# A change to a kernel

A Trainium2 kernel in raw Bass. Each change is traced through the code before it is run; then its result is given, and at the end why.

## The inputs

From the reference program:

~~~python
kernel_name = 'mk_xattn_ffn_d2_seqx_r4_5eabf1'
~~~

The reference program's inputs, by name, type and shape:

~~~text
x: float32 [16, 256, 256]
ctx_1024: float32 [16, 256, 256]
mask_1x1xSxS2_if1: int32 [1, 1, 256, 256]
L0_xattn_Wq: float32 [256, 256]
L0_xattn_bq: float32 [256]
L0_xattn_Wk: float32 [256, 256]
L0_xattn_bk: float32 [256]
L0_xattn_Wv: float32 [256, 256]
L0_xattn_bv: float32 [256]
L0_xattn_Wo: float32 [256, 256]
L0_xattn_bo: float32 [256]
L0_ffn_router_w: float32 [256, 16]
L0_ffn_router_b: float32 [16]
L0_ffn_gate_up_proj: float32 [16, 256, 512]
L0_ffn_gate_up_bias: float32 [16, 512]
L0_ffn_down_proj: float32 [16, 256, 256]
L0_ffn_down_bias: float32 [16, 256]
L1_xattn_Wq: float32 [256, 256]
L1_xattn_bq: float32 [256]
L1_xattn_Wk: float32 [256, 256]
L1_xattn_bk: float32 [256]
L1_xattn_Wv: float32 [256, 256]
L1_xattn_bv: float32 [256]
L1_xattn_Wo: float32 [256, 256]
L1_xattn_bo: float32 [256]
L1_ffn_w_gate: int32 [768, 256]
L1_ffn_w_up: int32 [768, 256]
L1_ffn_w_down: int32 [256, 768]
~~~

## The kernel

This version passes the check below. Parts that the changes do not touch are left out, as marked.

~~~python
from contextlib import ExitStack
import numpy as np
import concourse.bass as bass
from concourse import mybir
ALU = mybir.AluOpType
ACT = mybir.ActivationFunctionType
F32 = mybir.dt.float32
F32R = mybir.dt.float32r
F16 = mybir.dt.float16
BF16 = mybir.dt.bfloat16
I32 = mybir.dt.int32
U32 = mybir.dt.uint32
AX_X = mybir.AxisListType.X
P = 128
D = 256
KC = D // P
TOKENS = 4096
H = 16
E = 16
DH = D // H
UNIT = 256
UNITS = TOKENS // UNIT
QT = UNIT // P
EPS = 1e-5
MSTEP = 32768.0
MASKED = 65280.0 * MSTEP
# ... lines 27 to 34 stand in the diff
        @block.gpsimd
        def _(pool):
            for s in sems:
                pool.sem_clear(s)
def attention(nc, tag, x_in, x_out, ctx_t, w, masks, query_rows, key_rows, when, rows=None):
    with ExitStack() as ctx:
        def sb(name, shape, dt=F32):
            return ctx.enter_context(nc.sbuf_tensor(f"{tag}_{name}", shape, dt))
        adding = rows is not None
        K = 4
        kinds = query_rows is not None
# ... lines 46 to 53 left out
        ps_t = ctx.enter_context(nc.psum_tensor(f"{tag}_ps_t", [P, 2, QT, UNIT], F32))
# ... lines 55 to 61 left out
        wo = sb("wo", [P, 2, 4, D], F32R)
# ... lines 63 to 72 left out
        if adding:
            y_rows, slots_view, weights_view = rows
            slots = sb("slots", [P, UNITS * QT, K], U32)
            wts = sb("wts", [P, UNITS * QT, K])
            slot = sb("slot", [P, QT, K], U32)
            picked = sb("picked", [P, QT, K, D])
            tables_loaded = sem("tables_loaded"); slot_set = sem("slot_set"); picked_up = sem("picked_up"); added = sem("added")
        xin = sb("xin", [P, 2, QT, D])
# ... lines 81 to 86 left out
        v1 = sb("v1", [P, 2, QT, H, 32])
        stats = sb("stats", [P, QT, 6])
        mv = sb("mv", [P, QT, 2])
        rstd = sb("rstd", [P, QT])
        xn = sb("xn", [P, QT, D])
        xhi = sb("xhi", [P, KC, UNIT], F32R)
        xlo = sb("xlo", [P, KC, UNIT], F32R)
# ... lines 94 to 103 left out
        x_loaded = [sem("x_loaded0"), sem("x_loaded1")]
        ctx_loaded = [sem("ctx_loaded0"), sem("ctx_loaded1")]
        w_loaded = [sem(f"w_loaded{n}") for n in range(4)]
# ... lines 107 to 111 left out
        apart = sem("apart")
        scale = DH ** -0.5
        weights = [(w[name], dst, w_raw[:, 2 * n:2 * n + (4 if name == "wo" else 2)], scale if name == "wq" else 1.0)
                   for n, (name, dst) in enumerate((("wq", wq), ("wk", wk), ("wv", wv), ("wo", wo)))]
        def load_unit(sp, u, b):
            for q, view in enumerate(x_in(u)):
                sp.dma_start(xin[:, b, q], view).then_inc(x_loaded[b], 16)
            sp.dma_start(cin[:, b], ctx_t(u)).then_inc(ctx_loaded[b], 16)
        with nc.Block() as block:
            @block.sync
            def _(sp):
                for n, (src, dst, raw, by) in enumerate(weights):
                    sp.dma_start(raw, src).then_inc(w_loaded[n], 16)
# ... lines 125 to 130 left out
                if adding:
                    for n in range(8):
                        sp.dma_start(slots[16 * n:16 * n + 16], slots_view(n)).then_inc(tables_loaded, 16)
                        sp.dma_start(wts[16 * n:16 * n + 16], weights_view(n)).then_inc(tables_loaded, 16)
# ... lines 135 to 143 left out
            def _(act):
                for n, (src, dst, raw, by) in enumerate(weights):
                    act.wait_ge(w_loaded[n], 16)
                    nc.scalar.activation(dst[:, 0], raw, ACT.Copy, scale=by).then_inc(w_high, 1)
            @block.gpsimd
            def _(pool):
                nc.gpsimd.memset(ident[:], 0.0).then_inc(gp, 1)
                nc.gpsimd.memset(ident16[:], 0.0).then_inc(gp, 1)
                nc.gpsimd.memset(v1[:], 1.0).then_inc(gp, 1)
# ... lines 153 to 158 left out
            def _(dve):
# ... lines 160 to 165 left out
                nc.vector.tensor_scalar(bq[:], bq[:], DH ** -0.5, None, ALU.mult)
                if masks:
                    nc.vector.tensor_scalar(mbias[:], mraw[:], 0.0, -MASKED, ALU.is_equal, ALU.mult)
        c1 = CREDIT
        stats_done = sem("stats_done"); mv_done = sem("mv_done"); rs1 = sem("rs1"); rstd_done = sem("rstd_done")
        xn_done = sem("xn_done"); xt_done = sem("xt_done"); xhi_done = sem("xhi_done"); xlo_done = sem("xlo_done")
        chi_done = sem("chi_done"); clo_done = sem("clo_done"); xbo_done = sem("xbo_done")
        q_done = sem("q_done"); k_done = sem("k_done"); v_done = sem("v_done")
        qh_done = sem("qh_done"); ql_done = sem("ql_done"); kh_done = sem("kh_done"); kl_done = sem("kl_done")
        v1_done = sem("v1_done"); qs_stacked = sem("qs_stacked"); ks_stacked = sem("ks_stacked")
        s_done = sem("s_done"); max_done = sem("max_done"); mtr_done = sem("mtr_done"); mh_done = sem("mh_done")
        ml_done = sem("ml_done"); m_stacked = sem("m_stacked")
        st_done = sem("st_done"); exp_done = sem("exp_done"); pv_done = sem("pv_done")
        rec_done = sem("rec_done"); recs_done = sem("recs_done"); an_done = sem("an_done")
        ahi_done = sem("ahi_done"); alo_done = sem("alo_done"); alo3_done = sem("alo3_done"); wo_done = sem("wo_done"); y_done = sem("y_done")
# ... lines 181 to 189 stand in the diff
            def peeled(u):
                step(u, u % 2, 0 <= u < UNITS, 0 <= u + 1 < UNITS, u + 2 < UNITS, 0 <= u - 1)
            for u in range(-2, 2):
                peeled(u)
            with eng.Fori(1, (UNITS - ahead) // 2) as r:
                for b in range(2):
                    step(r * 2 + b, b, True, True, True, True)
            for u in range(UNITS - ahead, UNITS + 1):
                peeled(u)
        def start(eng, sems):
            for s in sems:
                eng.sem_inc(s, CREDIT)
        with nc.Block() as block:
            @block.sync
            def _(sp):
                def load(u, b):
                    sp.wait_ge(xn_done, c1 + 2 * (u - 1))
                    sp.wait_ge(xbo_done, c1 + u - 1)
                    sp.sem_inc(apart, 1)
                    sp.wait_ge(clo_done, c1 + u - 1)
                    sp.sem_inc(apart, 1)
                    load_unit(sp, u, b)
                def step(u, b, t, s, p, o):
# ... lines 213 to 216 left out
                    if p:
                        if t:
                            sp.wait_ge(st_done, c1 + 16 * u + 16)
                            sp.sem_inc(apart, 1)
                        for n in (0, 2, 1):
                            sp.wait_ge(ql_done if n == 1 else qh_done, c1 + u + 3)
                            sp.dma_start(qs[32 * n:32 * n + 32, b].rearrange("d (j m) t -> d j (m t)", m=2),
                                         nat[:, n % 2].rearrange("p m t -> p (m t)")).then_inc(qs_stacked, 16)
                        for n in (0, 1, 2):
                            sp.wait_ge(kl_done if n == 2 else kh_done, c1 + u + 3)
# ... lines 227 to 239 left out
                for b in range(2):
                    sp.sem_inc(stored[b], 16)
                run_units(sp, step, 4)
                for b in range(2):
                    sp.wait_ge(stored[b], 16 + 32 * (UNITS // 2))
            @block.gpsimd
            def _(pool):
                start(pool, counters["pool"])
                def pick(q):
                    for k in range(K):
                        nc.gpsimd.indirect_dma_start(picked[:, q, k], None, y_rows,
                                                     bass.IndirectOffsetOnAxis(ap=slot[:, q, k:k + 1], axis=0)).then_inc(picked_up, 16)
                def step(u, b, t, s, p, o):
                    def part_low(g):
                        pool.wait_ge(ahi_done, c1 + 4 * u + g + 1)
                        nc.gpsimd.tensor_tensor(alo[:, g], an[:, g % 2], ahi[:, g].bitcast(F32), ALU.subtract).then_inc(alo_done, 1)
                    def residual():
                        if adding:
                            pool.wait_ge(added, c1 + 8 * (u + 2))
                        pool.wait_ge(y_done, c1 + u)
                        pool.wait_ge(x_loaded[1 - b], (u + b) * 16 + 32)
                        for q in range(QT):
                            last = nc.gpsimd.tensor_tensor(xbo[:, 1 - b, q], xin[:, 1 - b, q], bo[:], ALU.add)
                        last.then_inc(xbo_done, 1)
# ... lines 264 to 267 left out
                            part_low(g)
                        return
                    n = u + 2
                    pool.wait_ge(mv_done, c1 + 2 * n + 2)
                    pool.wait_ge(xn_done, c1 + 2 * n)
                    pool.sem_inc(apart, 1)
# ... lines 274 to 285 stand in the diff
                    nc.gpsimd.tensor_copy(chi[:, b], cin[:, b]).then_inc(chi_done, 1)
                    pool.wait_ge(chi_done, c1 + n + 1)
                    nc.gpsimd.tensor_tensor(clo[:, b], cin[:, b], chi[:, b].bitcast(F32), ALU.subtract).then_inc(clo_done, 1)
                    if s:
                        residual()
                    for g in range(3):
                        if adding and g < QT and (not isinstance(u, int) or n + 1 < UNITS):
                            if g == 0:
                                pool.wait_ge(slot_set, c1 + n + 2)
                                pool.wait_ge(added, c1 + 8 * (n + 1))
                                pool.sem_inc(apart, 1)
# ... lines 297 to 305 left out
            def _(act):
                start(act, counters["act"])
                def step(u, b, t, s, p, o):
                    def exps(h):
                        act.wait_ge(st_done, c1 + 16 * u + h + 1)
                        act.wait_ge(pv_done, c1 + 4 * u + h // 4 - 1)
                        nc.scalar.activation(pt[:, h % 8], ps_t[:, h % 2, :, 0:span], ACT.Exp).then_inc(exp_done, 1)
                    def part_high(g):
                        act.wait_ge(an_done, c1 + 4 * u + g + 1)
                        act.wait_ge(wo_done, c1 + u)
                        nc.scalar.copy(ahi[:, g], an[:, g % 2]).then_inc(ahi_done, 1)
# ... lines 317 to 324 left out
                    for step_h in range(H + LAG):
                        if t and step_h < H:
                            exps(step_h)
                        if p and step_h == when["xhi"]:
                            act.wait_ge(xt_done, c1 + u + 3)
                            act.wait_ge(q_done, c1 + u + 2)
                            nc.scalar.copy(xhi[:], ps_a[:]).then_inc(xhi_done, 1)
# ... lines 332 to 337 left out
                    if s:
# ... lines 339 to 341 left out
                        nc.scalar.activation(mt[:, 0, :], ps_a[0:H, 0, :], ACT.Copy, scale=1.0 / MSTEP).then_inc(mh_done, 1)
# ... lines 343 to 347 left out
            def _(dve):
                start(dve, counters["dve"])
                def set_slots(n):
                    nc.vector.tensor_copy(slot[:], slots[:, bass.ds(n * QT, QT)]).then_inc(slot_set, 1)
# ... lines 352 to 354 left out
                def step(u, b, t, s, p, o):
# ... lines 356 to 361 left out
                    def spread(g):
                        dve.wait_ge(rec_done, c1 + 8 * u + 2 * g + 2)
                        dve.wait_ge(an_done, c1 + 4 * u + g)
                        dve.sem_inc(apart, 1)
                        nc.vector.stream_shuffle(recs[:], rec[:], [16 + i % 16 for i in range(32)]).then_inc(recs_done, 1)
                    def weigh(g):
                        dve.wait_ge(recs_done, c1 + 4 * u + g + 1)
                        dve.wait_ge(ahi_done, c1 + 4 * u + g - 1)
                        if g < 2:
                            dve.wait_ge(alo_done, c1 + 3 * u)
                            dve.wait_ge(alo3_done, c1 + u)
                        else:
                            dve.wait_ge(alo_done, c1 + 3 * u + g - 1)
                        nc.vector.tensor_tensor(an[:, g % 2], ps_o[:, g % 2, g // 2], recs[:], ALU.mult).then_inc(an_done, 1)
                    def project_low(part, hi_done, ps, bias, stacked, lo_done):
                        dve.wait_ge(hi_done, c1 + n + 1)
                        if s or t:
                            dve.wait_ge(stacked, (48 if stacked is qs_stacked else 96) * n)
                        for m in range(2):
                            last = nc.vector.scalar_tensor_tensor(nat[:, part, m], ps[:, m], bias[:, m:m + 1],
                                                                  nat[:, part - 1, m], ALU.add, ALU.subtract)
                        last.then_inc(lo_done, 1)
                    for step_h in range(H + LAG):
                        h = step_h - LAG
                        if s and h >= 0:
# ... lines 387 to 389 left out
                            nc.vector.reduce_max(mx[:, :, 8 * (h % 2) + h // 2], ps_s[:, h % 2, :, 0:span], AX_X).then_inc(max_done, 1)
                        if s and step_h == when["v1"]:
                            dve.wait_ge(v_done, c1 + u + 2)
                            dve.wait_ge(pv_done, c1 + 4 * u)
                            for q in range(QT):
                                last = nc.vector.tensor_tensor(v1[:, 1 - b, q, :, 0:DH],
# ... lines 396 to 415 stand in the diff
                                dve.wait_ge(stats_done, c1 + 2 * n + 1 + q)
# ... lines 417 to 422 stand in the diff
                            nc.vector.tensor_tensor(xlo[:], ps_a[:], xhi[:].bitcast(F32), ALU.subtract).then_inc(xlo_done, 1)
                        if p and step_h == when["ql"]:
                            project_low(1, qh_done, ps_a, bq, qs_stacked, ql_done)
                        if p and step_h == when["kl"]:
                            project_low(3, kh_done, ps_b, bk, ks_stacked, kl_done)
                        if t and step_h >= 6:
                            g = (step_h - 6) // 4
                            if step_h % 4 == 2:
                                invert(g, 0)
                            elif step_h % 4 == 3:
                                invert(g, 1)
                            elif step_h % 4 == 0:
# ... lines 435 to 437 left out
                        if o and step_h == when["y"]:
                            dve.wait_ge(wo_done, c1 + u)
                            dve.wait_ge(xbo_done, c1 + u)
                            dve.wait_ge(stored[1 - b], (u - 2 + b) * 16 + 16)
                            nc.vector.tensor_tensor(yout[:, 1 - b], ps_a[:], xbo[:, 1 - b], ALU.add).then_inc(y_done, 1)
                    if s:
# ... lines 444 to 446 left out
                        nc.vector.scalar_tensor_tensor(mt[:, 1, :], ps_a[0:H, 0, :], 1.0 / MSTEP, mt[:, 0, :],
                                                       ALU.mult, ALU.subtract).then_inc(ml_done, 1)
                    if t:
# ... lines 450 to 454 left out
                        nc.vector.tensor_tensor(alo[:, 3], an[:, 1], ahi[:, 3].bitcast(F32), ALU.subtract).then_inc(alo3_done, 1)
                run_units(dve, step, 4)
            @block.tensor
            def _(pe):
# ... lines 459 to 464 left out
                def step(u, b, t, s, p, o):
# ... lines 466 to 480 left out
                    for step_h in range(H + LAG):
# ... lines 482 to 525 left out
                        if p and step_h == when["xT"]:
                            pe.wait_ge(xn_done, c1 + 2 * n + 2)
                            pe.wait_ge(y_done, c1 + u)
                            pe.wait_ge(ml_done, c1 + u + 1)
# ... lines 530 to 532 left out
                            last.then_inc(xt_done, 1)
                        if p and step_h == when["q"]:
                            pe.wait_ge(xlo_done, c1 + n + 1)
# ... lines 536 to 539 left out
                        if p and step_h == when["k"]:
                            pe.wait_ge(clo_done, c1 + n + 1)
                            pe.wait_ge(v1_done, c1 + n)
# ... lines 543 to 546 left out
                    if s:
                        pe.wait_ge(max_done, c1 + 16 * (u + 1) + 16)
                        pe.wait_ge(ql_done, c1 + n + 1 if p else c1 + n)
# ... lines 550 to 553 left out
                    if p:
                        pe.wait_ge(kl_done, c1 + n + 1)
# ... lines 556 to 561 left out
def routed_experts(nc, x_in, w, y_dram, slots_dram, weights_dram):
    T = TOKENS // P
    C = 4
    CH = T // C
    K = 4
    R = SLOT_ROWS
    NH = TILES * (R // P)
    WS = 64.0
    LIMIT = 7.0
    ALPHA = 1.702
    with ExitStack() as ctx:
        def sb(name, shape, dt=F32):
            return ctx.enter_context(nc.sbuf_tensor(f"ex_{name}", shape, dt))
        def sem(name):
            return ctx.enter_context(nc.semaphore(f"ex_{name}"))
        rows_dram = nc.dram_tensor("moe_rows", [TOKENS, 2 * D], F16, kind="Internal").ap()
        gu_hi = sb("gu_hi", [P, E, KC, 2 * D], F16); gu_lo = sb("gu_lo", [P, E, KC, 2 * D], F16)
        dn_hi = sb("dn_hi", [P, E, KC, D], F16); dn_lo = sb("dn_lo", [P, E, KC, D], F16)
        g_bias = sb("g_bias", [P, E, 4]); d_bias = sb("d_bias", [E, D])
        bias_rows = sb("bias_rows", [P, E, D], F16); two_rows = sb("two_rows", [P, P], F16)
        wts = sb("wts", [P, T, K]); pos = sb("pos", [P, T, K], U32)
        token = sb("token", [P, NH], U32)
        expert = sb("expert", [1, TILES], U32)
        ident = sb("ident", [P, P]); ident16 = sb("ident16", [P, P], F16)
        apart = sem("apart")
        with ExitStack() as rctx:
            def rt(name, shape, dt=F32):
                return rctx.enter_context(nc.sbuf_tensor(f"rt_{name}", shape, dt))
            def rsem(name):
                return rctx.enter_context(nc.semaphore(f"rt_{name}"))
            ps_x = rctx.enter_context(nc.psum_tensor("rt_ps_x", [P, KC, C * P], F32))
# ... lines 593 to 599 stand in the diff
            half_iota = rt("half_iota", [P, NH], F16); tile_iota = rt("tile_iota", [1, TILES])
            token_id = rt("token_id", [P, T]); carry = rt("carry", [P, E, T]); one_e = rt("one_e", [P, E])
            xin = rt("xin", [P, 2, C, D]); xn = rt("xn", [P, 2, C, D]); xh = rt("xh", [P, 2, C, 2, D], F16)
            stats = rt("stats", [P, C, 6]); mv = rt("mv", [P, C, 2]); rstd = rt("rstd", [P, C])
            xt = rt("xt", [P, KC, C * P])
# ... lines 605 to 611 stand in the diff
            xt_done = rsem("xt_done"); xt_copied = rsem("xt_copied"); lg_done = rsem("lg_done"); lg_added = rsem("lg_added")
            bias_hi = rt("bias_hi", [E, D], F16); bias_lo = rt("bias_lo", [E, D], F16)
            bias_split = rsem("bias_split"); rows_set = rsem("rows_set"); bias_set = rsem("bias_set"); rows_zero = rsem("rows_zero"); placed = rsem("placed"); tables_stored = rsem("tables_stored")
            w_hi = rsem("w_hi"); w_lo = rsem("w_lo"); chosen = rsem("chosen"); max_done = rsem("max_done"); index_done = rsem("index_done")
            def chunks(eng, step):
                with eng.Fori(0, CH // 2 - 1) as r:
                    for b in range(2):
                        step(r * 2 + b, r, b, True)
                for b in range(2):
                    step(CH - 2 + b, CH // 2 - 1, b, False)
            with nc.Block() as block:
                @block.sync
                def _(sp):
                    sp.dma_start(rw[:], w["router_w"].rearrange("(c p) n -> p c n", p=P)).then_inc(loaded, 16)
                    sp.dma_start(rb[:], w["router_b"].partition_broadcast(P)).then_inc(loaded, 16)
                    sp.dma_start(g_bias[:].rearrange("p e f -> p (e f)"), w["gu_bias"]).then_inc(loaded, 16)
                    sp.dma_start(d_bias[:], w["d_bias"]).then_inc(loaded, 16)
                    def load(u, b):
                        sp.dma_start(xin[:, b], x_in[bass.ds(u * C * P, C * P), :].rearrange("(q p) d -> p q d", p=P)).then_inc(x_loaded[b], 16)
                    def load_weights(e, b):
                        sp.dma_start(raw[:, b, 0:KC], w["gate_up"][bass.ds(e * D, D), :].rearrange("(c p) n -> p c n", p=P)).then_inc(w_loaded[b], 16)
                        sp.dma_start(raw[:, b, KC].rearrange("p (c n) -> p c n", c=KC),
# ... lines 634 to 640 stand in the diff
                        sp.dma_start(bias_rows[row:row + 1].rearrange("p e d -> p (e d)"), half_of[:]).then_inc(bias_set, 16)
                    def step(u, r, b, more):
# ... lines 643 to 652 stand in the diff
                        sp.sem_inc(apart, 1)
                        sp.dma_start(rows_dram[bass.ds(u * C * P, C * P), :].rearrange("(q p) d -> p q d", p=P),
                                     xh[:, b].rearrange("p q a d -> p q (a d)")).then_inc(h_stored[b], 16)
                    chunks(sp, step)
                    for b in range(2):
                        sp.wait_ge(h_stored[b], 16 * (CH // 2 + 1))
                    sp.wait_ge(bias_set, 32)
                @block.gpsimd
                def _(pool):
# ... lines 662 to 665 left out
                    nc.gpsimd.iota(iota[:], [[1, E]], base=0, channel_multiplier=0, allow_small_or_imprecise_dtypes=True).then_inc(gp, 1)
                    nc.gpsimd.iota(fills[:], [[R, E]], base=0, channel_multiplier=0, allow_small_or_imprecise_dtypes=True).then_inc(gp, 1)
                    nc.gpsimd.iota(row_iota[:], [[1, P]], base=0, channel_multiplier=0, allow_small_or_imprecise_dtypes=True).then_inc(gp, 1)
                    nc.gpsimd.iota(half_iota[:], [[1, NH]], base=0, channel_multiplier=0, allow_small_or_imprecise_dtypes=True).then_inc(gp, 1)
# ... lines 670 to 678 left out
                    def step(u, r, b, more):
                        pool.wait_ge(mv_done, u * C + C)
                        pool.sem_inc(apart, 1)
                        nc.gpsimd.tensor_scalar(rstd[:], mv[:, :, 1], EPS, None, ALU.add).then_inc(var_done, 1)
                        pool.wait_ge(var_done, u + 1)
                        nc.gpsimd.tensor_tensor(rstd[:], rstd[:], half[:], ALU.pow).then_inc(rstd_done, 1)
                        pool.wait_ge(hi_done, u + 1)
                        nc.gpsimd.tensor_tensor(xh[:, b, :, 1], xn[:, b], xh[:, b, :, 0], ALU.subtract).then_inc(lo_done, 1)
                    pool.sem_inc(lo_done, CREDIT)
                    chunks(pool, step)
                @block.vector
                def _(dve):
                    dve.wait_ge(gp, 17)
                    dve.wait_ge(loaded, 64)
                    nc.vector.tensor_scalar(g_bias[:], g_bias[:], WS, None, ALU.mult).then_inc(chosen, 1)
                    dve.wait_ge(chosen, 1)
                    nc.vector.tensor_scalar(g_bias[:, :, 2:4], g_bias[:, :, 2:4], WS, None, ALU.add)
                    nc.vector.tensor_scalar(bias_hi[:], d_bias[:], WS, None, ALU.mult).then_inc(bias_split, 1)
                    dve.wait_ge(bias_split, 1)
                    nc.vector.scalar_tensor_tensor(bias_lo[:], d_bias[:], WS, bias_hi[:], ALU.mult, ALU.subtract).then_inc(bias_split, 1)
# ... lines 699 to 701 left out
                    dve.sem_inc(lg_added, CREDIT)
                    def choose(u, b):
                        dve.wait_ge(lg_done, CREDIT + u + 1)
                        nc.vector.tensor_tensor(logits[:], ps_l[:, b, 0:C * E].rearrange("p (q e) -> p q e", e=E),
                                                rb[:].unsqueeze(1).to_broadcast([P, C, E]), ALU.add).then_inc(lg_added, 1)
                        dve.wait_ge(lg_added, CREDIT + u + 1)
                        dve.sem_inc(apart, 1)
                        for q in range(C):
                            nc.vector.max(high[:, q], logits[:, q]).then_inc(max_done, 1)
                        dve.wait_ge(max_done, u * C + C)
                        dve.sem_inc(apart, 1)
                        for q in range(C):
                            nc.vector.max_index(where[:, q], high[:, q], logits[:, q]).then_inc(index_done, 1)
                        nc.vector.tensor_copy(best[:, bass.ds(u * C, C)], high[:, :, 0:K]).then_inc(chosen, 1)
                        dve.wait_ge(index_done, u * C + C)
                        nc.vector.tensor_copy(whichf[:, bass.ds(u * C, C)], where[:, :, 0:K]).then_inc(chosen, 1)
                    def step(u, r, b, prev):
                        dve.wait_ge(x_loaded[b], r * 16 + 16)
                        dve.sem_inc(apart, 1)
                        for q in range(C):
                            nc.vector.bn_stats(stats[:, q], xin[:, b, q]).then_inc(stats_done, 1)
                        dve.wait_ge(stats_done, u * C + C)
# ... lines 724 to 736 stand in the diff
                        for q in range(C):
# ... lines 738 to 743 stand in the diff
                        step(r * 2, r, 0, r * 2 - 1)
                        step(r * 2 + 1, r, 1, r * 2)
                    choose(CH - 1, 1)
# ... lines 747 to 762 stand in the diff
                    nc.scalar.copy(xh[0:1, 0, 0, 0, 0:E], rb[0:1])
                    chunks(act, step)
                @block.tensor
                def _(pe):
                    def step(u, r, b, more):
                        pe.wait_ge(xn_done, u * C + C)
                        for q in range(C):
                            for c in range(KC):
                                last = nc.tensor.transpose(ps_x[:, c, q * P:q * P + P], xn[:, b, q, c * P:c * P + P], ident[:])
                        last.then_inc(xt_done, 1)
                        pe.wait_ge(xt_copied, u + 1)
                        pe.wait_ge(lg_added, CREDIT + u - 1)
                        for q in range(C):
                            for c in range(KC):
                                last = nc.tensor.matmul(ps_l[:, b, q * E:q * E + E], xt[:, c, q * P:q * P + P], rw[:, c], start=c == 0, stop=c == KC - 1)
# ... lines 778 to 780 left out
                    for s in (xt_done, lg_done):
                        pe.sem_inc(s, CREDIT)
                    chunks(pe, step)
            ex = rt("ex", [P, T, K]); total = rt("total", [P, T])
            hot = rt("hot", [P, T, K, E]); prod = rt("prod", [P, T, K, E]); took = rt("took", [P, T, E], BF16)
            sums = rt("sums", [P, T, E]); upto = rt("upto", [P, E, T]); rank = rt("rank", [P, T, E])
            over = rt("over", [P, E, E]); tiles = rt("tiles", [P, E]); end = rt("end", [P, E]); first = rt("first", [P, E])
# ... lines 788 to 794 stand in the diff
                @block.sync
                def _(sp):
                    sp.wait_ge(placed, 1)
                    sp.dma_start(slots_dram.rearrange("(t p) k -> p t k", p=P), pos[:]).then_inc(tables_stored, 16)
                    sp.dma_start(weights_dram.rearrange("(t p) k -> p t k", p=P), wts[:]).then_inc(tables_stored, 16)
                    sp.wait_ge(tables_stored, 32)
                @block.vector
                def _(dve):
# ... lines 803 to 808 left out
                    nc.vector.tensor_tensor(ex[:], best[:, :, 0:K], best[:, :, 0:1].to_broadcast([P, T, K]), ALU.subtract).then_inc(ex_done, 1)
# ... lines 810 to 825 left out
                    then(nc.vector.tensor_tensor_scan(end[:], one_e[:], tiles[:], 0.0, ALU.mult, ALU.add))
                    then(nc.vector.tensor_tensor(first[:], end[:], tiles[:], ALU.subtract))
                    then(nc.vector.tensor_scalar(first[:], first[:], float(R), None, ALU.mult))
                    then(nc.vector.tensor_tensor(rank[:], upto[:].rearrange("p e t -> p t e"), sums[:], ALU.subtract))
                    then(nc.vector.tensor_tensor(rank[:], rank[:], ps_r[:, 1].rearrange("p (t e) -> p t e", e=E), ALU.add))
                    then(nc.vector.tensor_tensor(rank[:], rank[:], first[:].unsqueeze(1).to_broadcast([P, T, E]), ALU.add))
                    then(nc.vector.tensor_tensor(prod[:], hot[:], rank[:].unsqueeze(2).to_broadcast([P, T, K, E]), ALU.mult))
                    then(nc.vector.reduce_sum(posf[:], prod[:], axis=AX_X))
                    nc.vector.tensor_copy(pos[:], posf[:]).then_inc(placed, 1)
                    dve.wait_ge(placed, 1)
                    then(nc.vector.tensor_scalar(lane[:], pos[:], P - 1, None, ALU.bitwise_and))
                    nc.vector.tensor_copy(lanef[:], lane[:]).then_inc(lanef_done, 1)
                    dve.wait_ge(lanef_done, 1)
# ... lines 839 to 847 stand in the diff
                            nc.vector.tensor_scalar(at_group[:, s, k], half_iota[:], groupf[:, t, k:k + 1], token_id[:, t:t + 1],
                                                    ALU.is_equal, ALU.mult).then_inc(groups_done, 1)
                    then(nc.vector.tensor_tensor(past[:], end[0:1].unsqueeze(1).to_broadcast([1, TILES, E]),
                                                 tile_iota[:].unsqueeze(2).to_broadcast([1, TILES, E]), ALU.is_le))
                    then(nc.vector.reduce_sum(owner[:], past[:], axis=AX_X))
                    nc.vector.tensor_scalar(expert[:], owner[:], float(E - 1), None, ALU.min)
                    dve.wait_ge(inverted, 1)
                    then(nc.vector.tensor_scalar(tokenf[:], ps_t[:, 0:NH], float(TOKENS // 2), None, ALU.add))
                    nc.vector.tensor_copy(token[:], tokenf[:])
                @block.gpsimd
# ... lines 858 to 867 stand in the diff
                    nc.scalar.activation(ex[:], ex[:], ACT.Exp).then_inc(ex_done, 1)
                @block.tensor
                def _(pe):
                    pe.wait_ge(took_done, 1)
                    nc.tensor.matmul(ps_r[:, 0], ones[:], took[:].rearrange("p t e -> p (t e)"), start=True, stop=True)
                    nc.tensor.matmul(ps_r[:, 1], before[:], took[:].rearrange("p t e -> p (t e)"), start=True, stop=True).then_inc(rank_done, 1)
                    for t in range(T):
# ... lines 875 to 881 stand in the diff
                    pe.sem_inc(inverted, 1)
        with ExitStack() as cctx:
            def cb(name, shape, dt=F32):
                return cctx.enter_context(nc.sbuf_tensor(f"cp_{name}", shape, dt))
            def csem(name):
                return cctx.enter_context(nc.semaphore(f"cp_{name}"))
            ps_x = cctx.enter_context(nc.psum_tensor("cp_ps_x", [P, 2, 2, KC, R], F16))
# ... lines 889 to 891 left out
            rows = cb("rows", [P, 2, 2, 2 * D], F16)
            xt = cb("xt", [P, 2, 2, KC, R], F16)
            gate = cb("gate", [P, 2, 2, R]); up = cb("up", [P, 2, 2, R]); sg = cb("sg", [P, 2, 2, R])
            act_f = cb("act_f", [P, 2, 2, R]); a_hi = cb("a_hi", [P, 2, 2, R], F16); a_lo = cb("a_lo", [P, 2, 2, R], F16)
            yout = cb("yout", [P, 2, 2, D])
            idx_set = csem("idx_set"); xt_done = csem("xt_done"); xt_copied = csem("xt_copied"); gu_done = csem("gu_done")
            gate_done = csem("gate_done"); up_done = csem("up_done"); upg_done = csem("upg_done"); sg_done = csem("sg_done")
            act_done = csem("act_done"); ahi_done = csem("ahi_done"); alo_done = csem("alo_done")
            y_done = csem("y_done"); y_copied = csem("y_copied")
            gathered = [csem("gathered0"), csem("gathered1")]; stored = [csem("stored0"), csem("stored1")]
            def run(eng, counts, step):
                for s in counts:
                    eng.sem_inc(s, CREDIT)
# ... lines 905 to 923 left out
            with nc.Block() as block:
                @block.sync
                def _(sp):
                    def step(i, b):
                        if live(i, -2):
                            sp.wait_ge(y_copied, at(i - 2))
                            sp.sem_inc(apart, 1)
                            sp.dma_start(y_dram[bass.ds((i - 2) * R, R), :].rearrange("(q p) d -> p q d", p=P), yout[:, b]).then_inc(stored[b], 16)
                    for s in stored:
                        sp.sem_inc(s, PAIR_CREDIT)
# ... lines 934 to 937 left out
                def _(pool):
                    def step(i, b):
                        if live(i, 3):
                            n = 1 - b
                            pool.wait_ge(idx_set, at(i + 3))
                            pool.wait_ge(xt_done, at(i + 1))
                            pool.sem_inc(apart, 1)
                            for h in range(2):
                                nc.gpsimd.indirect_dma_start(rows[:, n, h], None, rows_dram[:, :],
                                                             bass.IndirectOffsetOnAxis(ap=slot_token[:, n, h:h + 1], axis=0)).then_inc(gathered[n], 16)
                        if live(i, 0):
                            pool.wait_ge(ahi_done, at(i))
                            pool.wait_ge(y_done, at(i - 2))
                            nc.gpsimd.tensor_tensor(a_lo[:, b], act_f[:, b], a_hi[:, b], ALU.subtract).then_inc(alo_done, 1)
# ... lines 952 to 1029 left out
def gated_ffn(nc, x_in, x_out, w):
    U = 512
    UN = TOKENS // U
    QT = U // P
    HC = 768 // P
    S = float(np.float32(1.0 / 127.0))
    with ExitStack() as ctx:
        def sb(name, shape, dt=F32):
            return ctx.enter_context(nc.sbuf_tensor(f"ff_{name}", shape, dt))
        def sem(name):
            return ctx.enter_context(nc.semaphore(f"ff_{name}"))
# ... lines 1041 to 1049 left out
        xin = sb("xin", [P, 2, QT, D])
        xres = sb("xres", [P, 2, QT, D])
        stats = sb("stats", [P, QT, 6]); mv = sb("mv", [P, QT, 2]); rstd = sb("rstd", [P, QT])
        xn = sb("xn", [P, QT, D])
        xhi = sb("xhi", [P, 2, KC, U], F32R); xlo = sb("xlo", [P, 2, KC, U], F32R)
# ... lines 1055 to 1057 left out
        w_loaded = [sem(f"w_loaded{n}") for n in range(6)]
# ... lines 1059 to 1097 left out
        c1 = CREDIT
        res_loaded = [sem("res_loaded0"), sem("res_loaded1")]
        stats_done = sem("stats_done"); mv_done = sem("mv_done"); rs1 = sem("rs1"); rstd_done = sem("rstd_done")
        xn_done = sem("xn_done"); xt_done = sem("xt_done"); xhi_done = sem("xhi_done"); xlo_done = sem("xlo_done")
# ... lines 1102 to 1265 left out
def build(nc, ins, out, only=None):
# ... lines 1267 to 1286 left out
    if only in (None, "L0"):
# ... lines 1288 to 1294 left out
    if only in (None, "ML1"):
        routed_experts(nc, ins["x1in"] if only else x1, ins, *experts)
    if only in (None, "L1", "ML1"):
        attention(nc, "l1", by_position(ins["x1in"] if only else x1), by_position(x3), ctx_units(ins["ctxT1"]), weights("L1"), None, ins["query_rows1"], ins["key_rows1"], WHEN1,
                  None if only == "L1" else (experts[0], table(experts[1]), table(experts[2])))
    if only in (None, "FFN"):
        gated_ffn(nc, wide(ins["x1in"] if only else x3), wide(out), ins)
_ORDER = np.array([(4 * jj + 2 * m + par) * DH + d for m in range(2) for par in range(2) for d in range(DH) for jj in range(4)])
def layout(i):
# ... lines 1304 to 1316 left out
    for layer in ("L0", "L1"):
# ... lines 1318 to 1321 left out
        wo = np.zeros((H, 2, DH, D), np.float32)
# ... lines 1323 to 1347 left out
~~~

## The check

Each version is built for the chip and then run in the instruction-level simulator with its race detector on. The run must end, and the outputs must be finite and agree with the reference within bounds. A version can fail by a data race, a semaphore race, a deadlock, NaN or inf, wrong values, a read of memory that it has not written, or a refusal by the build. The simulator fills memory that was never written with NaN and refuses most reads of bytes that still belong to an earlier tile.

## Change 1, to the kernel above

~~~diff
--- before.py
+++ after.py
@@ -27,8 +27,8 @@
 SLOT_ROWS = 256
 TILES = 80
 LAG = 2
-WHEN0 = {"v1": 0, "stats": 1, "xT": 6, "xhi": 7, "xlo": 9, "q": 11, "qh": 12, "ql": 13, "k": 13, "kh": 14, "kl": 15, "wo": 1, "y": 2}
-WHEN1 = {"v1": 0, "stats": 1, "xT": 7, "xhi": 8, "xlo": 10, "q": 11, "qh": 12, "ql": 13, "k": 14, "kh": 15, "kl": 16, "wo": 1, "y": 2}
+WHEN0 = {"v1": 0, "stats": 1, "xn": None, "xT": 6, "xhi": 7, "xlo": 9, "q": 11, "qh": 12, "ql": 13, "k": 13, "kh": 13, "kl": 14, "wo": 0, "y": 2}
+WHEN1 = {"v1": 2, "add": 0, "stats": 0, "xn": 3, "xT": 7, "xhi": 8, "xlo": 9, "q": 12, "qh": 14, "ql": 14, "k": 15, "kh": 15, "kl": 17, "wo": 1, "y": 3}
 CREDIT = 16
 def clear(nc, sems):
     with nc.Block() as block:
@@ -181,9 +181,9 @@
         stored = [sem("stored0"), sem("stored1")]
         counters = {
             "act": [xhi_done, qh_done, kh_done, mh_done, exp_done, ahi_done],
-            "dve": [stats_done, mv_done, xlo_done, ql_done, kl_done, v1_done, max_done, ml_done,
+            "dve": [stats_done, mv_done, *([] if when["xn"] is None else [xn_done]), xlo_done, ql_done, kl_done, v1_done, max_done, ml_done,
                     rec_done, recs_done, an_done, alo3_done, y_done],
-            "pool": [rs1, rstd_done, xn_done, chi_done, clo_done, xbo_done, alo_done],
+            "pool": [rs1, rstd_done, *([xn_done] if when["xn"] is None else []), chi_done, clo_done, xbo_done, alo_done],
             "pe": [xt_done, q_done, k_done, v_done, s_done, mtr_done, st_done, pv_done, wo_done],
         }
         def run_units(eng, step, ahead=2):
@@ -274,12 +274,13 @@
                     nc.gpsimd.tensor_scalar(rstd[:], mv[:, :, 1], EPS, None, ALU.add).then_inc(rs1, 1)
                     pool.wait_ge(rs1, c1 + n + 1)
                     nc.gpsimd.tensor_tensor(rstd[:], rstd[:], half[:], ALU.pow).then_inc(rstd_done, 1)
-                    pool.wait_ge(rstd_done, c1 + n + 1)
-                    pool.wait_ge(xt_done, c1 + n)
-                    pool.sem_inc(apart, 1)
-                    for q in range(QT):
-                        nc.gpsimd.tensor_scalar(xn[:, q], xin[:, b, q], mv[:, q, 0:1], rstd[:, q:q + 1],
-                                                ALU.subtract, ALU.mult).then_inc(xn_done, 1)
+                    if when["xn"] is None:
+                        pool.wait_ge(rstd_done, c1 + n + 1)
+                        pool.wait_ge(xt_done, c1 + n)
+                        pool.sem_inc(apart, 1)
+                        for q in range(QT):
+                            nc.gpsimd.tensor_scalar(xn[:, q], xin[:, b, q], mv[:, q, 0:1], rstd[:, q:q + 1],
+                                                    ALU.subtract, ALU.mult).then_inc(xn_done, 1)
                     pool.wait_ge(ctx_loaded[b], (n - b) * 8 + 16)
                     pool.wait_ge(v_done, c1 + n - 1)
                     pool.sem_inc(apart, 1)
@@ -396,20 +397,22 @@
                                                                ps_b[:, q].rearrange("p (h d) -> p h d", d=DH),
                                                                bv[:].rearrange("p (h d) -> p h d", d=DH), ALU.add)
                             last.then_inc(v1_done, 1)
+                        if p and adding and step_h == when["add"]:
+                            dve.wait_ge(x_loaded[b], (n - b) * 16 + 32)
+                            dve.wait_ge(picked_up, n * (16 * QT * K) + 16 * QT * K)
+                            for k in range(K):
+                                for q in range(QT):
+                                    if k:
+                                        dve.wait_ge(added, c1 + 8 * n + 2 * k - 1 + q)
+                                    nc.vector.scalar_tensor_tensor(xin[:, b, q], picked[:, q, k], wts[:, bass.ds(n * QT + q, 1), k], xin[:, b, q],
+                                                                   ALU.mult, ALU.add).then_inc(added, 1)
+                            if not isinstance(u, int) or n + 1 < UNITS:
+                                set_slots(n + 1)
                         if p and step_h == when["stats"]:
                             dve.wait_ge(x_loaded[b], (n - b) * 16 + 32)
                             if adding:
-                                dve.wait_ge(picked_up, n * (16 * QT * K) + 16 * QT * K)
-                                for k in range(K):
-                                    for q in range(QT):
-                                        if k:
-                                            dve.wait_ge(added, c1 + 8 * n + 2 * k - 1 + q)
-                                        nc.vector.scalar_tensor_tensor(xin[:, b, q], picked[:, q, k], wts[:, bass.ds(n * QT + q, 1), k], xin[:, b, q],
-                                                                       ALU.mult, ALU.add).then_inc(added, 1)
-                                if not isinstance(u, int) or n + 1 < UNITS:
-                                    set_slots(n + 1)
                                 dve.wait_ge(added, c1 + 8 * (n + 1))
-                                dve.sem_inc(apart, 1)
+                            dve.sem_inc(apart, 1)
                             for q in range(QT):
                                 nc.vector.bn_stats(stats[:, q], xin[:, b, q]).then_inc(stats_done, 1)
                             for q in range(QT):
@@ -417,6 +420,12 @@
                                 dve.wait_ge(xn_done, c1 + 2 * n)
                                 dve.sem_inc(apart, 1)
                                 nc.vector.bn_aggr(mv[:, q], stats[:, q]).then_inc(mv_done, 1)
+                        if p and step_h == when["xn"]:
+                            dve.wait_ge(rstd_done, c1 + n + 1)
+                            dve.wait_ge(xt_done, c1 + n)
+                            for q in range(QT):
+                                nc.vector.tensor_scalar(xn[:, q], xin[:, b, q], mv[:, q, 0:1], rstd[:, q:q + 1],
+                                                        ALU.subtract, ALU.mult).then_inc(xn_done, 1)
                         if p and step_h == when["xlo"]:
                             dve.wait_ge(xhi_done, c1 + n + 1)
                             dve.wait_ge(q_done, c1 + n)
@@ -593,7 +602,7 @@
             ps_l = rctx.enter_context(nc.psum_tensor("rt_ps_l", [P, 2, 512], F32))
             ps_r = rctx.enter_context(nc.psum_tensor("rt_ps_r", [P, 2, 512], F32))
             ps_t = rctx.enter_context(nc.psum_tensor("rt_ps_t", [P, 512], F32))
-            raw = rt("raw", [P, 2, 3, 2 * D])
+            raw = rt("raw", [P, 4, 3, 2 * D])
             rw = rt("rw", [P, KC, E]); rb = rt("rb", [P, E]); half = rt("half", [P, C])
             before = rt("before", [P, P], BF16); ones = rt("ones", [P, P], BF16)
             iota = rt("iota", [P, E]); fills = rt("fills", [P, E]); row_iota = rt("row_iota", [P, P], F16)
@@ -605,7 +614,7 @@
             logits = rt("logits", [P, C, E]); high = rt("high", [P, C, 8]); where = rt("where", [P, C, 8], U32)
             best = rt("best", [P, T, K]); whichf = rt("whichf", [P, T, K])
             loaded = rsem("loaded"); gp = rsem("gp")
-            x_loaded = [rsem("x_loaded0"), rsem("x_loaded1")]; w_loaded = [rsem("w_loaded0"), rsem("w_loaded1")]
+            x_loaded = [rsem("x_loaded0"), rsem("x_loaded1")]; w_loaded = [rsem(f"w_loaded{n}") for n in range(4)]
             h_stored = [rsem("h_stored0"), rsem("h_stored1")]
             stats_done = rsem("stats_done"); mv_done = rsem("mv_done"); var_done = rsem("var_done"); rstd_done = rsem("rstd_done")
             xn_done = rsem("xn_done"); hi_done = rsem("hi_done"); lo_done = rsem("lo_done")
@@ -634,7 +643,8 @@
                                      w["down"][bass.ds(e * D, D), :].rearrange("(c p) n -> p c n", p=P)).then_inc(w_loaded[b], 16)
                     for b in range(2):
                         load(b, b)
-                        load_weights(b, b)
+                        load_weights(2 * b, 2 * b)
+                        load_weights(2 * b + 1, 2 * b + 1)
                     sp.wait_ge(rows_zero, 1)
                     sp.wait_ge(bias_split, 2)
                     for row, half_of in enumerate((bias_hi, bias_lo)):
@@ -643,10 +653,10 @@
                         if more:
                             sp.wait_ge(xn_done, u * C + C)
                             load(u + 2, b)
-                        for n in range(2 if more or b == 0 else 0):
+                        for n in range(2 if more else 0):
                             sp.wait_ge(w_lo, u * 4 + 2 * n + 2)
                             sp.sem_inc(apart, 1)
-                            load_weights(u * 2 + n + 2, n)
+                            load_weights(u * 2 + n + 4, 2 * b + n)
                         sp.wait_ge(hi_done, u + 1)
                         sp.sem_inc(apart, 1)
                         sp.wait_ge(lo_done, CREDIT + u + 1)
@@ -724,13 +734,6 @@
                         dve.sem_inc(apart, 1)
                         for q in range(C):
                             nc.vector.bn_aggr(mv[:, q], stats[:, q]).then_inc(mv_done, 1)
-                        for n in range(2):
-                            e = u * 2 + n
-                            dve.wait_ge(w_hi, e * 2 + 2)
-                            nc.vector.scalar_tensor_tensor(gu_lo[:, bass.ds(e, 1)].rearrange("p o c n -> p (o c) n"), raw[:, n, 0:KC], WS,
-                                                           gu_hi[:, bass.ds(e, 1)].rearrange("p o c n -> p (o c) n"), ALU.mult, ALU.subtract).then_inc(w_lo, 1)
-                            nc.vector.scalar_tensor_tensor(dn_lo[:, bass.ds(e, 1)].rearrange("p o c n -> p (o c) n"), raw[:, n, KC].rearrange("p (c n) -> p c n", c=KC), WS,
-                                                           dn_hi[:, bass.ds(e, 1)].rearrange("p o c n -> p (o c) n"), ALU.mult, ALU.subtract).then_inc(w_lo, 1)
                         dve.wait_ge(rstd_done, u + 1)
                         dve.wait_ge(lo_done, CREDIT + u - 1)
                         dve.wait_ge(xt_done, CREDIT + u - 1)
@@ -738,6 +741,13 @@
                             nc.vector.tensor_scalar(xn[:, b, q], xin[:, b, q], mv[:, q, 0:1], rstd[:, q:q + 1], ALU.subtract, ALU.mult).then_inc(xn_done, 1)
                         if prev is not None:
                             choose(prev, 1 - b)
+                        for n in range(2):
+                            e = u * 2 + n
+                            dve.wait_ge(w_hi, e * 2 + 2)
+                            nc.vector.scalar_tensor_tensor(gu_lo[:, bass.ds(e, 1)].rearrange("p o c n -> p (o c) n"), raw[:, 2 * b + n, 0:KC], WS,
+                                                           gu_hi[:, bass.ds(e, 1)].rearrange("p o c n -> p (o c) n"), ALU.mult, ALU.subtract).then_inc(w_lo, 1)
+                            nc.vector.scalar_tensor_tensor(dn_lo[:, bass.ds(e, 1)].rearrange("p o c n -> p (o c) n"), raw[:, 2 * b + n, KC].rearrange("p (c n) -> p c n", c=KC), WS,
+                                                           dn_hi[:, bass.ds(e, 1)].rearrange("p o c n -> p (o c) n"), ALU.mult, ALU.subtract).then_inc(w_lo, 1)
                     step(0, 0, 0, None)
                     step(1, 0, 1, 0)
                     with dve.Fori(1, CH // 2) as r:
@@ -747,16 +757,16 @@
                 @block.scalar
                 def _(act):
                     def step(u, r, b, more):
-                        for n in range(2):
-                            e = u * 2 + n
-                            act.wait_ge(w_loaded[n], u * 32 + 32)
-                            nc.scalar.activation(gu_hi[:, bass.ds(e, 1)].rearrange("p o c n -> p (o c) n"), raw[:, n, 0:KC], ACT.Copy, scale=WS).then_inc(w_hi, 1)
-                            nc.scalar.activation(dn_hi[:, bass.ds(e, 1)].rearrange("p o c n -> p (o c) n"), raw[:, n, KC].rearrange("p (c n) -> p c n", c=KC), ACT.Copy, scale=WS).then_inc(w_hi, 1)
                         act.wait_ge(xn_done, u * C + C)
                         act.wait_ge(h_stored[b], r * 16 + 16)
                         nc.scalar.copy(xh[:, b, :, 0], xn[:, b]).then_inc(hi_done, 1)
                         act.wait_ge(xt_done, CREDIT + u + 1)
                         nc.scalar.copy(xt[:], ps_x[:]).then_inc(xt_copied, 1)
+                        for n in range(2):
+                            e = u * 2 + n
+                            act.wait_ge(w_loaded[2 * b + n], r * 32 + 32)
+                            nc.scalar.activation(gu_hi[:, bass.ds(e, 1)].rearrange("p o c n -> p (o c) n"), raw[:, 2 * b + n, 0:KC], ACT.Copy, scale=WS).then_inc(w_hi, 1)
+                            nc.scalar.activation(dn_hi[:, bass.ds(e, 1)].rearrange("p o c n -> p (o c) n"), raw[:, 2 * b + n, KC].rearrange("p (c n) -> p c n", c=KC), ACT.Copy, scale=WS).then_inc(w_hi, 1)
                     for s in h_stored:
                         act.sem_inc(s, 16)
                     act.wait_ge(loaded, 64)
@@ -788,7 +798,7 @@
             posf = rt("posf", [P, T, K]); lane = rt("lane", [P, T, K], U32);
             lanef = rt("lanef", [P, T, K]); groupf = rt("groupf", [P, T, K])
             past = rt("past", [1, TILES, E]); owner = rt("owner", [1, TILES]); tokenf = rt("tokenf", [P, NH])
-            at_lane = rt("at_lane", [P, 4, K, P], F16); at_group = rt("at_group", [P, 4, K, NH], F16)
+            at_lane = rt("at_lane", [P, 2, K, P], F16); at_group = rt("at_group", [P, 2, K, NH], F16)
             step_done = rsem("step_done"); ex_done = rsem("ex_done"); took_done = rsem("took_done"); rank_done = rsem("rank_done")
             lanes_done = rsem("lanes_done"); lanef_done = rsem("lanef_done"); groups_done = rsem("groups_done"); added = rsem("added"); inverted = rsem("inverted")
             with nc.Block() as block:
@@ -839,9 +849,9 @@
                     then(nc.vector.tensor_tensor(groupf[:], posf[:], lanef[:], ALU.subtract))
                     then(nc.vector.tensor_scalar(groupf[:], groupf[:], 1.0 / P, None, ALU.mult))
                     for t in range(T):
-                        s = t % 4
-                        if t >= 4:
-                            dve.wait_ge(added, t - 3)
+                        s = t % 2
+                        if t >= 2:
+                            dve.wait_ge(added, t - 1)
                         for k in range(2):
                             nc.vector.tensor_scalar(at_lane[:, s, k], row_iota[:], lanef[:, t, k:k + 1], None, ALU.is_equal).then_inc(groups_done, 1)
                         for k in range(K):
@@ -858,10 +868,10 @@
                 def _(pool):
                     pool.wait_ge(lanef_done, 1)
                     for t in range(T):
-                        if t >= 4:
-                            pool.wait_ge(added, t - 3)
+                        if t >= 2:
+                            pool.wait_ge(added, t - 1)
                         for k in range(2, K):
-                            nc.gpsimd.tensor_scalar(at_lane[:, t % 4, k], row_iota[:], lanef[:, t, k:k + 1], None, ALU.is_equal).then_inc(lanes_done, 1)
+                            nc.gpsimd.tensor_scalar(at_lane[:, t % 2, k], row_iota[:], lanef[:, t, k:k + 1], None, ALU.is_equal).then_inc(lanes_done, 1)
                 @block.scalar
                 def _(act):
                     act.wait_ge(ex_done, 1)
@@ -875,7 +885,7 @@
                         pe.wait_ge(lanes_done, 2 * (t + 1))
                         pe.wait_ge(groups_done, (K + 2) * (t + 1))
                         for k in range(K):
-                            last = nc.tensor.matmul(ps_t[:, 0:NH], at_lane[:, t % 4, k], at_group[:, t % 4, k],
+                            last = nc.tensor.matmul(ps_t[:, 0:NH], at_lane[:, t % 2, k], at_group[:, t % 2, k],
                                                     start=t == 0 and k == 0, stop=t == T - 1 and k == K - 1)
                         last.then_inc(added, 1)
                     pe.wait_ge(added, T)
~~~

### Trace

1. The hunks, in order.
- Stage tables: new steps, "xn" None for L0 and 3 for L1, and "add": 0 for L1.
- `counters`: `xn_done` moves from "pool" to "dve" when "xn" is set.
- Pool step: the xn writes, with the `rstd_done`/`xt_done` waits and an `apart`, become conditional.
- DVE step: the expert add leaves the stats stage for its own stage; `apart` becomes unconditional.
- DVE step: a new xn stage.
- Router: `raw` goes from 2 to 4 slots, `w_loaded` from 2 to 4 semaphores.
- SP: four weight loads up front, refill of e+4 into slot 2b+n.
- DVE and ACT: the weight splits move to the end of the step (DVE: after `choose`; ACT: after the xt copy).
- `at_lane`, `at_group` and the inversion loops: ring of 4 becomes ring of 2.

2. Keys. L0 passes `rows=None`, so `if p and adding and step_h == when["add"]` stops at `adding` and the missing key is never read. `step_h == None` is false on every trip, so L0 has no DVE xn. The largest stage is "kl": 17, and `range(H + LAG)` is 0..17, so it runs.

3. `xn_done` credit. For L1, DVE both adds CREDIT and makes the two increments per unit. For n=0, DVE's `dve.wait_ge(xn_done, c1 + 2 * n)` needs 16, given by `start(dve, ...)`. Pool needs the same 16. After u=-2 the value is 18, which PE's `c1 + 2 * n + 2` asks for. One engine makes every increment.

4. Operands of the DVE xn. It reads xin, mv and rstd.
- xin after the add: stats first waits `added` for c1+8(n+1), and xn follows on the same queue.
- mv: Pool waits `mv_done` c1+2n+2 before making rstd, and DVE waits `rstd_done` c1+n+1, so both aggregates have completed.
- rstd: the second Pool operation carries `rstd_done`.
- The Vector engine takes two `[P, 1]` scalars if they share a dtype, as the Trainium skill's VectorE page states; both are F32 in SBUF.

5. Overwrites around xn. Could xn(n) be written while PE transposes n-1? `dve.wait_ge(xt_done, c1 + n)` closes that. Could Pool overwrite rstd while xn(n-1) reads it? Pool's `xn_done` wait of c1+2n precedes its rstd write. mv is guarded by the same wait before `bn_aggr`. For xin, SP's `load` waits `xn_done` c1+2(u-1), both increments of unit u-2, plus `xbo_done`. The next tenant arrives after both readers.

6. Can the new wait lock DVE and Pool? At step_h 3, DVE waits for rstd(n). Pool's visible path there is `mv_done` (DVE stage 0), `xn_done` of n-1, then rs1. Pool's `y_done` wait in `residual()` comes after rstd, and DVE issues y at 3 after xn in code order. Pool's previous step ends in `part_low`, fed by an_done/ahi_done of the previous step, which DVE has already passed. Trip u=-2 has only p, so nothing else is involved. No cycle.

7. The add at stage 0. It waits `picked_up` for unit n; the gathers were issued in Pool's previous step after `slot_set`, which DVE set then. In step u=-1, n=1, `set_slots(1)` ran at u=-2. The per-k waits on `added` are unchanged: for n=1, k=1, q=0 it needs c1+9, one past the first increment of that unit. The initial gathers stand in left-out lines.

8. Other stages of L1. v1 at 2 waits `v_done` and `pv_done` c1+4u; PE's k at 15 waits `v1_done` c1+n, so ps_b is read before it is overwritten. y at 3 precedes xT at 7, which waits `y_done` c1+u. ql shares step 14 with ACT's qh: does DVE block something that ACT needs? ACT passes exps(14) first, needing PE around score 14; if that score needs max of h=12, DVE's reduce for h=12 sits above ql in step 14. PE's interior (lines 482 to 525) is left out; the printed waits show no cycle.

9. L0 tables. kh at 13 follows k at 13 on PE, and kl at 14 waits `kh_done`. wo at 0 depends on ahi/alo of the previous step. These dependencies are on previous-step work or on PE's or ACT's same step; the PE lines that would show wo's own waits are left out.

10. Weight ring. SP loads experts 0..3 into slots 0..3, two DMAs of 16 each per slot. ACT at u=0 waits `w_loaded[0]`, `[1]` for 32; at u=1, `[2]`, `[3]` for 32; at u=2 (r=1), `[0]` for 64. SP at u=0 loads 4, 5 into slots 0, 1; at u=5, 14, 15 into slots 2, 3; u=6 and 7 load none. All 16 arrive, and e=2u+n always sits in slot 2(u%2)+n.

11. Refill hazard. SP waits `w_lo` for 4u+2n+2, both low halves of e=2u+n; they waited `w_hi` e*2+2, so ACT's reads are complete too. Refill pairs on one semaphore are never mixed with an earlier pair in flight, since that pair had to reach its full count first. The DMA page's warning about shared semaphores is thus met.

12. Router order. DVE step u: xn, `choose(u-1)`, then waits `w_hi`. ACT reaches the splits after `xn_done`, `h_stored` and `xt_done`. PE needs only xn, `xt_copied` and `lg_added` of earlier chunks, so it delivers xt. SP step u holds its store of u behind `w_lo` of u; ACT needs that store only at u+2. x(u+2) is issued before the `w_lo` wait. For u=0, DVE finishes w_lo 2 and 4, SP proceeds; for u=7, nothing is left waiting, and `choose(7)` needs lg_done of 7 only.

13. ACT's warm copy into `xh[0:1, 0, 0, 0, 0:E]` now stands next to the hi copy that overwrites it. Both are on ACT, whose queue is strict FIFO, with an `xn_done` wait between; neither reads the other's result. The copy carried no semaphore before either, so this is a small doubt only.

14. Space. Per partition: raw 12288 → 24576; at_lane 4096 → 2048; at_group 5120 → 2560 (NH=160); net +7680. Sum of the printed router tensors: outer 110784; first rt group 59936 (raw, 3 x 8192 for xin/xn/xh, xt 4096, carry 2048, the rest small); second group 38144. Total 208864 bytes against about 208 KiB. The margin is about 4,000, more than padding of a few tiny tensors needs. Two more semaphores are far from the 256 on the core, of which some are reserved.

15. Ring of 2. At t=2, writers wait `added` ≥ 1, meaning t=0's matmuls have finished; at t=31, ≥ 30, t=29's. PE uses `t % 2` for both operands and still waits groups_done 6(t+1) and lanes_done 2(t+1). The three engines agree on slot and distance.

16. Weighing. No fault follows from the printed lines. The riskiest new access is DVE's xn reading rstd and mv while Pool makes rstd, closed by `dve.wait_ge(rstd_done, c1 + n + 1)` and Pool's `xn_done` wait. Remaining doubt lies in hidden PE/ACT stage order and the close SBUF total. The forecast is a pass.

Verdict before the run: it passes the check (chance of passing: 86 in 100).

### Result

The version failed with a data race.

~~~text
RaceCondition: Single-core race (core 0)
WRITE(rt_xh) without proper synchronization with prior op WRITE(rt_xh) which is Activation instruction #421, but this WRITE is only synchronized with Activation instructions through #420.
Prior Instruction I-5123 : ACT TensorCopy wait:S[rt_loaded]>=64 out=[dt.float16@rt_xh_set:[[4096, 1], [1, 16]]] in=[dt.float32@rt_rb_set:[[16, 1], [1, 16]]] 
Current Instruction I-5141 : ACT TensorCopy wait:S[rt_h_stored0]>=R[Activation_tmp_5138] out=[dt.float16@rt_xh_set:[[4096, 128], [512, 4], [1, 256]]] in=[dt.float32@rt_xn_set:[[2048, 128], [1, 1024]]]  update:S[rt_hi_done]++1
~~~

## Trying a fix

Step 13 named this pair of ACT writes but trusted the queue order. Prior I-5123, ACT instruction #421, is the warm copy from `rb`; I-5141, waiting on `rt_h_stored0`, is the first `hi_done` copy, synchronized only through #420. The moved splits took the `w_hi` to `xn_done` chain away. A repair needs completion order or disjoint bytes. The row `wts[0:1, 0]` gives the latter within this block: no printed line of it touches `wts`.

~~~diff
--- before.py
+++ after.py
@@ -771,5 +771,5 @@
                         act.sem_inc(s, 16)
                     act.wait_ge(loaded, 64)
-                    nc.scalar.copy(xh[0:1, 0, 0, 0, 0:E], rb[0:1])
+                    nc.scalar.copy(wts[0:1, 0], rb[0:1, 0:K])
                     chunks(act, step)
                 @block.tensor
~~~

The early copy no longer shares bytes with the hi copies, and `loaded` at 64 still covers its read of `rb`. Later writes of `wts` come in the next block, after this one ends. No count, credit or space total changes, and the moved splits stay. The remaining risks are a left-out line of the first block that uses `wts`, and a second race that this one hid, in the router or in the attention stages. A pass is likely. Chance of passing: 85 in 100.

The patched version passed the check.

The run confirms that moving the warm copy's output off `xh` cures the race by removing the shared bytes, and no second fault showed; the patched version was not run on a chip. No overlap and no part of the change is given up. That later writes of `wts` stand in the next block is a guess at left-out lines: the printed ones there only store it.

## Why change 1 failed

The deciding rule, from the message, is that queue order alone does not order two writes of ACT. Before the change, DVE's `w_hi` waits for 2 and 4 at u=0 stood in front of its `xn` writes, and those increments came from ACT instructions behind the warm copy. The Trainium skill's PSUM page calls ScalarE's queue strict FIFO; no run here shows whether the two writes could land out of order on a chip, so harm there is unclear.

The trace in hindsight. Step 13 went wrong. It looked at the exact pair and dismissed it: "Both are on ACT, whose queue is strict FIFO, with an `xn_done` wait between". It assumed that FIFO issue means finished writes, and that a wait standing between the two orders them. It also argued that "The copy carried no semaphore before either", without asking what had protected the copy then.

Following `xn_done` back at u=0 would have shown that it no longer proves that the warm copy, or any ACT instruction after it, has finished. Step 12 described this new order but checked it only for deadlock. Step 16 is false where it says "No fault follows from the printed lines": both ACT writes, and the chain that the change removed, are printed.

Step 7 has a slip too: for n=1, k=1, q=0 the value c1+9 is that unit's first increment itself, not one past it; the wait is still right.

To carry over. When a block with its waits moves later in a loop, list every unsignalled access before the loop and trace whether the remaining waits still prove its completion; a same-engine overwrite on ACT needs such proof in this checker.
